# Masked score matmul order on the tensor engine, and the split of the vector engine's adjacency scan into stages

A Trainium2 kernel in raw Bass, reviewed for correctness before it was run.

## The reference

~~~python
import numpy as np
import jax
import jax.numpy as jnp
def _softmax(x, axis=-1):
    return jax.nn.softmax(x, axis=axis)
def _gelu(x):
    return jax.nn.gelu(x, approximate=True)
def _silu(x):
    return jax.nn.silu(x)
def _sigmoid(x):
    return jax.nn.sigmoid(x)
def _layernorm(x, axis=-1, eps=1e-05):
    m = jnp.mean(x, axis=axis, keepdims=True)
    v = jnp.var(x, axis=axis, keepdims=True)
    return (x - m) / jnp.sqrt(v + eps)
def _scatter_add(tgt, idx, src, axis=0):
    return tgt.at[idx].add(src)
def _segment_sum(src, seg, n):
    return jax.ops.segment_sum(src, seg, n)
kernel_name = 'mk_adj_resnorm_d2_adj_r2_2f37e4'
def setup_inputs(seed: int=0):
    np.random.seed(seed)
    _w = jnp.asarray
    def _rec_inputs():
        import jax
        import jax.numpy as jnp
        _gk = jax.random.key(seed)
        x = -0.001003 + 1 * jax.random.normal(jax.random.fold_in(_gk, 1), (6144, 128), jnp.float32)
        _w = (1.0 + jnp.arange(6144, dtype=jnp.float32)) ** (-0.5)
        _w = _w / _w.mean()
        _pij = jnp.clip(0.000325521 * _w[:, None] * _w[None, :], 0.0, 1.0)
        _a = jax.random.uniform(jax.random.fold_in(_gk, 2), (6144, 6144)) < _pij
        adj = _a.astype(jnp.int32)
        return (x, adj)
    x, adj = _rec_inputs()
    def _L0_gnn_setup():
        import jax, jax.numpy as jnp
        import numpy as np
        M = 6144
        N = 6144
        D = 128
        TEMPERATURE = 0.07
        NEG_PAD = jnp.float32(-2 ** 32 + 1)
        key = jax.random.key(seed)
        k1, k2, k3, k4 = jax.random.split(key, 4)
        xx_anchor = jax.random.normal(k1, (M, D), dtype=jnp.float32)
        inp = jax.random.normal(k2, (N, D), dtype=jnp.float32)
        adj = (jax.random.uniform(k3, (M, N)) < 0.002).astype(jnp.int32)
        limit = jnp.sqrt(6.0 / (D + D)).astype(jnp.float32)
        weight = jax.random.uniform(k4, (D, D), minval=-limit, maxval=limit, dtype=jnp.float32)
        return {'xx_anchor': xx_anchor, 'input': inp, 'adj': adj, 'weight': weight}
    _L0_gnn_all = _L0_gnn_setup()
    _L0_gnn_in = {k: v for k, v in _L0_gnn_all.items() if k in ('input', 'weight')}
    del _L0_gnn_all
    def _L1_gnn_setup():
        import jax, jax.numpy as jnp
        import numpy as np
        NEG_INF = -9000000000000000.0
        LEAKY_SLOPE = 0.01
        key = jax.random.key(seed)
        k1, k2, k3, k4 = jax.random.split(key, 4)
        N, F = (4096, 128)
        inp = jax.random.normal(k1, (N, F), dtype=jnp.float32)
        adj = jax.random.randint(k2, (N, N), 0, 2, dtype=jnp.int32)
        gain = 1.414
        limW = gain * np.sqrt(6.0 / (F + F))
        W = jax.random.uniform(k3, (F, F), minval=-limW, maxval=limW, dtype=jnp.float32)
        lima = gain * np.sqrt(6.0 / (2 * F + 1))
        a = jax.random.uniform(k4, (2 * F, 1), minval=-lima, maxval=lima, dtype=jnp.float32)
        return {'input': inp, 'adj': adj, 'W': W, 'a': a}
    _L1_gnn_all = _L1_gnn_setup()
    _L1_gnn_in = {k: v for k, v in _L1_gnn_all.items() if k in ('W', 'a')}
    del _L1_gnn_all
    return {'x': x, 'adj': adj, 'L0_gnn_input': _L0_gnn_in['input'], 'L0_gnn_weight': _L0_gnn_in['weight'], 'L1_gnn_W': _L1_gnn_in['W'], 'L1_gnn_a': _L1_gnn_in['a']}
def reference(x, adj, L0_gnn_input, L0_gnn_weight, L1_gnn_W, L1_gnn_a):
    import jax
    import jax.numpy as jnp
    def _L0_gnn_ref(xx_anchor, input, adj, weight):
        import jax, jax.numpy as jnp
        import numpy as np
        M = 6144
        N = 6144
        D = 128
        TEMPERATURE = 0.07
        NEG_PAD = jnp.float32(-2 ** 32 + 1)
        anchor_adj = jnp.einsum('md,de,ne->mn', xx_anchor, weight, input)
        scores = jnp.where(adj > 0, anchor_adj, NEG_PAD)
        atten = jax.nn.softmax(scores / TEMPERATURE, axis=1)
        return atten @ input
    def _L1_gnn_ref(input, adj, W, a):
        import jax, jax.numpy as jnp
        import numpy as np
        NEG_INF = -9000000000000000.0
        LEAKY_SLOPE = 0.01
        F_ = W.shape[0]
        h = input @ W
        a1, a2 = (a[:F_, 0], a[F_:, 0])
        s1 = h @ a1
        s2 = h @ a2
        e = jax.nn.leaky_relu(s1[:, None] + s2[None, :], negative_slope=LEAKY_SLOPE)
        masked = jnp.where(adj > 0, e, jnp.float32(NEG_INF))
        attention = jax.nn.softmax(masked, axis=1)
        return attention @ h
    x = _layernorm(x + _L0_gnn_ref(x, L0_gnn_input, adj, L0_gnn_weight), axis=-1)
    x = _layernorm(x + _L1_gnn_ref(x, adj, L1_gnn_W, L1_gnn_a), axis=-1)
    return x
_drawn_inputs = setup_inputs
def setup_inputs(seed=0):
    import zlib
    import numpy as np
    out = dict(_drawn_inputs(seed))
    spreads = {}
    factors = {}
    for name, (base, spread) in spreads.items():
        noise = np.random.default_rng([zlib.crc32(name.encode()), seed]).standard_normal(out[name].shape)
        drawn = base * np.exp(spread * noise) if base else spread * noise
        out[name] = jnp.asarray(drawn.astype(out[name].dtype))
    for name, factor in factors.items():
        out[name] = (out[name] * factor).astype(out[name].dtype)
    return out
~~~

## The kernel before

This version passed the check below.

Parts that the change does not touch are left out, as marked.

~~~python
from contextlib import ExitStack, contextmanager
import concourse.bass as bass
from concourse import mybir
P = 128
U = 3
W = 2 * U
SUB = 3
G = SUB * P
PIECES = 12
AHEAD = 3
RING = 3
V_STAGES = ((0, 1), (1, 2), (2, 4), (4, 7), (7, 9))
A_STAGES = ((9, 10), (10, 11), (11, 12))
V_PIECES = V_STAGES[-1][-1]
A_PIECES = PIECES - V_PIECES
TEMPERATURE = 0.07
SLOPE = 0.01
EPS = 1e-5
BIG = 2.0 ** 60
LEAST = -3.0e38
ALU = mybir.AluOpType
ACT = mybir.ActivationFunctionType
AX = mybir.AxisListType
F32 = mybir.dt.float32
BF16 = mybir.dt.bfloat16
I32 = mybir.dt.int32
U32 = mybir.dt.uint32
def graph_attention_kernel(nc, x, xT, adjT, feat, w0, w1, w1T, a, x1_dram, table, masks, out):
    N, D = feat.shape
    NG = N // G
    C = N // P
    PC = C // PIECES
    PER_RING = V_PIECES // RING
    TURNS = C // U
    DEN = D
    COLT, COLTS = D + 1, D + 2
    LATE = 2
    HW = D + 3
    ROWT = D + 3
    WX = D + 4
    PADROW = NG * N
    LOC = C + 2
    scan_src = adjT[0:NG * N, :].rearrange("(g p c) i -> g p c i", c=C, p=P)
    x_rows = x.rearrange("(g s p) d -> g p s d", s=SUB, p=P)
    x1_rows = x1_dram.rearrange("(g s p) d -> g p s d", s=SUB, p=P)
    out_rows = out.rearrange("(g s p) d -> g p s d", s=SUB, p=P)
    table_rows = table.rearrange("(g s p) d -> g p s d", s=SUB, p=P)
    xT_groups = xT.rearrange("d (g i) -> g d i", i=G)
    with ExitStack() as ctx:
        def sb(name, shape, dt=F32):
            return ctx.enter_context(nc.sbuf_tensor(name, shape, dt))
        def pb(name, shape, dt=F32):
            return ctx.enter_context(nc.psum_tensor(name, shape, dt))
        def sem(name):
            return ctx.enter_context(nc.semaphore(name))
        ident = sb("ident", [P, P])
        before = sb("before", [P, P])
        shift = sb("shift", [P, P])
        steps = sb("steps", [P, P])
        ones = sb("ones", [P, P])
        mask_w = sb("mask_w", [P, P], BF16)
        zrow = sb("zrow", [1, 512], BF16)
        big = sb("big", [P, 1])
        iota_s = sb("iota_s", [P, U * P])
        iota_turn = sb("iota_turn", [1, TURNS])
        onesC = sb("onesC", [P, C])
        w0_sb = sb("w0_sb", [P, D])
        w1x = sb("w1x", [P, WX])
        w1T_sb = sb("w1T_sb", [P, D])
        a_sb = sb("a_sb", [P, 2])
        mean0 = sb("mean0", [P, D])
        mean1 = sb("mean1", [P, D])
        scan_buf = sb("scan_buf", [P, RING + 1, PC, G], I32)
        occ = sb("occ", [P, C])
        present = sb("present", [P, C])
        prefix = sb("prefix", [P, C])
        local = sb("local", [P, LOC], BF16)
        offs = sb("offs", [P, 2])
        first = sb("first", [P, 1])
        reached = sb("reached", [P, W * P], BF16)
        place_i = sb("place_i", [P, W], I32)
        place0 = sb("place0", [P, W])
        place = sb("place", [P, W])
        real = sb("real", [P, W])
        rank = sb("rank", [P, W])
        ahead = sb("ahead", [P, W, C], BF16)
        ccol = sb("ccol", [P, W])
        jcol = sb("jcol", [P, W])
        mrow = sb("mrow", [P, W])
        group_row = sb("group_row", [P, 1])
        lists = sb("lists", [P, (NG + 1) * C, 2], I32)
        turn_flags = sb("turn_flags", [1, TURNS])
        turn_n = sb("turn_n", [1, 2])
        turn_sum = sb("turn_sum", [1, 2])
        bounds = sb("bounds", [1, 3 * (NG + 1)], I32)
        idx = sb("idx", [P, U, 2], I32)
        st_feat = sb("st_feat", [P, U, HW])
        st_mask = sb("st_mask", [P, U, G], I32)
        V = sb("V", [P, C * HW])
        F = sb("F", [P, C * G], BF16)
        S = sb("S", [P, C * G])
        kst = sb("kst", [P, U, P])
        kT = sb("kT", [P, U, P])
        fill = sb("fill", [P, U, G], BF16)
        prob = sb("prob", [P, U, G])
        M = sb("M", [P, G])
        mcol = sb("mcol", [P, SUB])
        mrow_t = sb("mrow_t", [P, SUB])
        rterm = sb("rterm", [P, 2, SUB])
        diag = sb("diag", [P, SUB, P])
        xT_sb = sb("xT_sb", [P, 2 * G])
        xres = sb("xres", [P, 2 * G])
        qT = sb("qT", [P, G])
        rden = sb("rden", [P, SUB])
        full = sb("full", [P, 2 * SUB])
        rdf = sb("rdf", [P, SUB])
        empty = sb("empty", [P, 2 * SUB])
        y = sb("y", [P, SUB, D])
        stats = sb("stats", [P, SUB, 6])
        mv = sb("mv", [P, SUB, 2])
        mvs = sb("mvs", [P, NG * SUB, 2])
        rstd = sb("rstd", [P, NG * SUB])
        var = sb("var", [P, NG * SUB])
        half = sb("half", [P, NG * SUB], I32)
        rsq = sb("rsq", [P, NG * SUB])
        shifts = sb("shifts", [P, NG * SUB])
        xn = sb("xn", [P, SUB, D])
        xsum = sb("xsum", [P, NG])
        xmean = sb("xmean", [P, 1])
        hrow = sb("hrow", [P, SUB, HW])
        s1col = sb("s1col", [P, NG * SUB])
        ps_T = pb("ps_T", [P, U, P])
        ps_S = pb("ps_S", [P, U, 512])
        ps_O = pb("ps_O", [P, SUB, D + 1])
        ps_B = pb("ps_B", [P, G])
        ps_L = pb("ps_L", [P, 512])
        ps_X = pb("ps_X", [P, 512])
        s_load = sem("s_load")
        s_feat = sem("s_feat")
        s_ones = sem("s_ones")
        s_const = sem("s_const")
        s_vconst = sem("s_vconst")
        s_wx = sem("s_wx")
        s_w1x = sem("s_w1x")
        s_mean = sem("s_mean")
        s_meanc = sem("s_meanc")
        s_xmean = sem("s_xmean")
        s_scan = [sem(f"s_scan{b}") for b in range(RING)]
        s_piece_v = sem("s_piece_v")
        s_scan_a = sem("s_scan_a")
        s_occ_a = sem("s_occ_a")
        s_occ_free = sem("s_occ_free")
        s_tot = sem("s_tot")
        s_off = sem("s_off")
        s_bound = sem("s_bound")
        s_reach = sem("s_reach")
        s_pick = sem("s_pick")
        s_list = sem("s_list")
        s_small = sem("s_small")
        s_small_free = sem("s_small_free")
        s_apart = sem("s_apart")
        s_idx = sem("s_idx")
        s_gf = [sem(f"s_gf{u}") for u in range(U)]
        s_gm = [sem(f"s_gm{u}") for u in range(U)]
        s_feed = sem("s_feed")
        s_kst = sem("s_kst")
        s_tr = sem("s_tr")
        s_kt = sem("s_kt")
        s_fill = sem("s_fill")
        s_mst = sem("s_mst")
        s_raw = sem("s_raw")
        s_sc = sem("s_sc")
        s_max = sem("s_max")
        s_mT = sem("s_mT")
        s_diag = sem("s_diag")
        s_diag_flat = sem("s_diag_flat")
        s_flat = sem("s_flat")
        s_mb = sem("s_mb")
        s_dif = sem("s_dif")
        s_p = sem("s_p")
        s_pv = sem("s_pv")
        s_pre = sem("s_pre")
# ... lines 183 to 194 left out
        feat_all = S[:, 0:C * D]
        xnT = qT
        diag_flat = xn
        y_all = scan_buf[:, :, :, :].rearrange("p b c i -> p (b c i)")[:, 0:NG * G].bitcast(F32)
# ... lines 199 to 276 left out
        def _(pool):
# ... lines 278 to 281 left out
            nc.gpsimd.memset(hrow[:, :, DEN:DEN + 1], 1.0)
            nc.gpsimd.iota(iota_s[:, :], [[1, U * P]], base=0, channel_multiplier=0, allow_small_or_imprecise_dtypes=True)
            nc.gpsimd.iota(iota_turn[:, :], [[P * U, TURNS]], base=0, channel_multiplier=0,
                           allow_small_or_imprecise_dtypes=True)
            nc.gpsimd.iota(place_i[:, :], [[P, W]], base=0, channel_multiplier=1)
            nc.gpsimd.memset(group_row[:, :], float(-PADROW))
            nc.gpsimd.memset(V[:, :].rearrange("p (r w) -> p r w", w=HW)[:, :, DEN:DEN + 1], 1.0)
            pool.wait_ge(s_ones, 1)
            for target, base, op in ((ident, 0, ALU.is_equal), (before, 0, ALU.is_gt), (shift, -1, ALU.is_equal)):
                nc.gpsimd.affine_select(out=target[:, :], in_=ones[:, :], pattern=[[1, P]], compare_op=op,
                                        fill=0.0, base=base, channel_multiplier=-1)
            nc.gpsimd.affine_select(out=local[:, C:C + 1], in_=ones[:, 0:1], pattern=[[0, 1]], compare_op=ALU.is_gt,
                                    fill=0.0, base=0, channel_multiplier=1).then_inc(s_const, 1)
            def fetch(layer, k, end=None):
                at = listed(pool, k, end)
# ... lines 297 to 339 left out
        def _(act):
# ... lines 341 to 347 left out
            def weights():
# ... lines 349 to 353 left out
                nc.scalar.mul(mean0[:, :], ps_X[:, 0:D], 1.0 / N).then_inc(s_meanc, 1)
            def scan(g, stage, load_next=True):
                if stage == 0:
                    act.wait_ge(s_occ_free, g + 1)
# ... lines 358 to 374 left out
                    act.wait_ge(s_dif, k + 2)
                    for u in range(U):
                        act.wait_ge(s_pv, k * U + u + 1 + C - U)
                        nc.scalar.activation(prob[:, u, :], S[:, bass.ds((slot + u) * G, G)], ACT.Exp,
                                             scale=scale).then_inc(s_p, 1)
            def queries(g):
                act.wait_ge(s_pre, g + 1)
                nc.scalar.copy(qT[:, :], ps_L[:, 0:G]).then_inc(s_q, 1)
            def listed_rounds(g):
                act.wait_ge(s_list, g + 1)
                apart(act)
                return rounds(act, 0, g)
            def scores(lo, hi):
                with act.Fori(lo, hi) as k:
                    slot = ring(act, k)
                    at = listed(act, k)
                    act.wait_ge(s_feed, k * U + 2 * U)
                    nc.scalar.copy(kst[:, :, :],
                                   V[:, bass.ds(slot * HW, U * HW)].rearrange("p (u w) -> p u w", u=U)[:, :, 0:D]
                                   ).then_inc(s_kst, 1)
                    act.wait_ge(s_tr, k + 1)
                    nc.scalar.copy(kT[:, :, :], ps_T[:, :, :]).then_inc(s_kt, 1)
                    act.wait_ge(s_mst, 16 * k + 16)
                    nc.scalar.activation(fill[:, :, :], F[:, bass.ds(slot * G, U * G)].rearrange("p (u i) -> p u i", u=U),
                                         ACT.Relu, scale=-BIG, bias=big[:, 0:1]).then_inc(s_fill, 1)
                    act.wait_ge(s_fill, k + 1)
                    act.dma_start(masks[bass.ds(at, 1), :, :, :].rearrange("t p u i -> (t p) u i"),
                                  fill[:, :, :]).then_inc(s_mst, 16)
                    for u in range(U):
                        act.wait_ge(s_raw, k * U + u + 1)
                        nc.scalar.copy(S[:, bass.ds((slot + u) * G, G)], ps_S[:, u, 0:G]).then_inc(s_sc, 1)
            def new_rows(g):
                act.wait_ge(s_xT, g + 1)
                nc.scalar.activation(xnT[:, :], ps_X[:, 0:G], ACT.Copy,
                                     accum_out=xsum[:, bass.ds(g, 1)]).then_inc(s_xTc, 1)
                act.wait_ge(s_h, g + 1)
                act.wait_ge(s_st, 32 * g + 32)
                hx = ps_X[:, 0:SUB * WX].rearrange("p (s w) -> p s w", s=SUB)
                nc.scalar.copy(hrow[:, :, 0:D], hx[:, :, 0:D])
                nc.scalar.copy(hrow[:, :, COLT:HW], hx[:, :, COLT:HW])
                nc.scalar.copy(s1col[:, bass.ds(g * SUB, SUB)], hx[:, :, ROWT:WX].rearrange("p s o -> p (s o)")
                               ).then_inc(s_hc, 1)
                act.wait_ge(s_hc, g + 1)
                act.dma_start(table_rows[bass.ds(g, 1), :, :, :].rearrange("g p s d -> (g p) s d"),
                              hrow[:, :, :]).then_inc(s_st, 16)
                act.dma_start(x1_rows[bass.ds(g, 1), :, :, :].rearrange("g p s d -> (g p) s d"),
                              xn[:, :, :]).then_inc(s_st, 16)
            def attend1(g):
                lo, hi = rounds(act, 1, g)
                act.wait_ge(s_flat, g + 1)
                with act.Fori(lo, hi) as k:
                    slot = ring(act, k)
                    for u in range(U):
                        nc.scalar.activation(S[:, bass.ds((slot + u) * G, G)], ps_S[:, 0, 0:G], ACT.Identity,
                                             bias=V[:, bass.ds((slot + u) * HW + COLTS, 1)]).then_inc(s_sc, 1)
                exponentials(lo, hi, 1.0)
            def attend0(g, scans, scores_next, first=False, last=False):
                lo, hi = rounds(act, 0, g)
                if scores_next:
                    lo_next, hi_next = listed_rounds(g + 1)
                if not first:
                    new_rows(g - 1)
                if scans:
                    scan(g + AHEAD, 0)
                if scores_next:
                    queries(g + 1)
                exponentials(lo, hi, 1.0 / TEMPERATURE)
                if scans:
                    scan(g + AHEAD, 1)
                if scores_next:
                    scores(lo_next, hi_next)
                if scans:
                    scan(g + AHEAD, 2, load_next=not last)
            for g in range(AHEAD):
                if g == AHEAD - 1:
                    weights()
                    queries(0)
                    scores(*listed_rounds(0))
                for stage in range(len(A_STAGES)):
                    scan(g, stage)
            attend0(0, True, True, first=True)
            with act.Fori(1, NG - AHEAD - 1) as g:
                attend0(g, True, True)
            attend0(NG - AHEAD - 1, True, True, last=True)
            with act.Fori(NG - AHEAD, NG - 1) as g:
                attend0(g, False, True)
            attend0(NG - 1, False, False)
            new_rows(NG - 1)
            act.wait_ge(s_mean, 2)
            nc.scalar.copy(mean1[:, :], ps_X[:, 0:D]).then_inc(s_meanc, 1)
            def store_output(g):
                act.dma_start(out_rows[NG - 1 - g], y_all[:, g * G:(g + 1) * G].rearrange("p (s d) -> p s d", s=SUB)
                              ).then_inc(s_out, 16)
            with act.Fori(0, NG - 1) as g:
                attend1(g)
            act.wait_ge(s_rstd, 1)
            for g in range(NG - LATE):
                for n in range(g * SUB, (g + 1) * SUB):
                    rows = y_all[:, n * D:(n + 1) * D]
                    last = nc.scalar.activation(rows, rows, ACT.Identity, scale=rstd[:, n:n + 1], bias=shifts[:, n:n + 1])
                last.then_inc(s_norm, 1)
                act.wait_ge(s_norm, g + 1)
                store_output(g)
            attend1(NG - 1)
            for g in range(NG - LATE, NG):
                act.wait_ge(s_xn, g + LATE + 1)
                store_output(g)
            act.wait_ge(s_out, 16 * NG)
        @block.tensor
        def _(pe):
            pe.sem_inc(s_pv, C)
            pe.wait_ge(s_const, 1)
            def compact(g):
                pe.wait_ge(s_tot, g + 1)
                count = prefix[:, C - 1:C]
                nc.tensor.matmul(ps_L[:, 0:C], steps[:, :], prefix[:, :], start=True, stop=True)
                nc.tensor.matmul(ps_L[:, C:C + 1], shift[:, :], count, start=True, stop=True)
                nc.tensor.matmul(ps_L[:, C + 1:C + 2], before[:, :], count, start=True, stop=True)
                nc.tensor.matmul(ps_L[:, C + 2:C + 3], ones[:, :], count, start=True, stop=True).then_inc(s_off, 1)
                pe.wait_ge(s_bound, g + 1)
                apart(pe)
                with steps_of(pe, g) as (j, _):
                    pe.wait_ge(s_reach, j + 1)
                    for u in range(W):
                        last = nc.tensor.matmul(ps_L[:, 64 * (u + 1):64 * (u + 1) + LOC],
                                                reached[:, u * P:(u + 1) * P], local[:, :], start=True, stop=True)
                    last.then_inc(s_pick, 1)
            def transpose_maximum(gg):
                pe.wait_ge(s_max, gg + 1)
                for s in range(SUB):
                    last = nc.tensor.transpose(ps_B[:, s * P:(s + 1) * P], M[:, s * P:(s + 1) * P], ident[:, :])
                last.then_inc(s_mT, 1)
            def zero_sums(gg):
                pe.wait_ge(s_O_free, gg + 1)
                nc.tensor.matmul(ps_O[:, :, :].rearrange("p s d -> p (s d)"), zrow[:, 0:P], zrow[:, 0:SUB * (D + 1)],
                                 start=True, stop=False, skip_group_check=True)
            def broadcast(layer, gg):
                if layer == 1:
                    pe.wait_ge(s_diag_flat, gg - NG + 1)
                    nc.tensor.matmul(ps_S[:, 0, 0:G], ones[:, :], diag_flat[:, :, :].rearrange("p s i -> p (s i)"),
                                     start=True, stop=True).then_inc(s_flat, 1)
                pe.wait_ge(s_diag, gg + 1)
                nc.tensor.matmul(ps_B[:, :], ones[:, :], diag[:, :, :].rearrange("p s i -> p (s i)"),
                                 start=True, stop=True).then_inc(s_mb, 1)
            def sums(lo, hi):
                with pe.Fori(lo, hi) as k:
                    slot = ring(pe, k)
                    for u in range(U):
                        pe.wait_ge(s_p, k * U + u + 1)
                        for s in range(SUB):
                            last = nc.tensor.matmul(ps_O[:, s, :], prob[:, u, s * P:(s + 1) * P],
                                                    V[:, bass.ds((slot + u) * HW, D + 1)], start=False, stop=False,
                                                    skip_group_check=True)
                        last.then_inc(s_pv, 1)
                nc.tensor.matmul(ps_O[:, :, :].rearrange("p s d -> p (s d)"), zrow[:, 0:P], zrow[:, 0:SUB * (D + 1)],
                                 start=False, stop=True, skip_group_check=True).then_inc(s_O, 1)
            def queries(g, lists_done):
                pe.wait_ge(s_list, lists_done)
                pe.wait_ge(s_small, 32 * g + 32)
                nc.tensor.matmul(ps_L[:, 0:G], w0_sb[:, :], xT_sb[:, bass.ds((g % 2) * G, G)],
                                 start=True, stop=True).then_inc(s_pre, 1)
            def scores(g, lo, hi):
                pe.wait_ge(s_q, g + 1)
                apart(pe)
                with pe.Fori(lo, hi) as k:
                    pe.wait_ge(s_kst, k + 1)
                    for u in range(U):
                        last = nc.tensor.transpose(ps_T[:, u, :], kst[:, u, :], ident[:, :])
                    last.then_inc(s_tr, 1)
                    pe.wait_ge(s_kt, k + 1)
                    for u in range(U):
                        nc.tensor.matmul(ps_S[:, u, 0:G], kT[:, u, :], qT[:, :], start=True, stop=False)
                        if u == 0:
                            pe.wait_ge(s_fill, k + 1)
                        nc.tensor.matmul(ps_S[:, u, 0:G], mask_w[:, :], fill[:, u, :], start=False, stop=True
                                         ).then_inc(s_raw, 1)
            def new_rows(g):
                pe.wait_ge(s_xn, g + 1)
                for s in range(SUB):
                    last = nc.tensor.transpose(ps_X[:, s * P:(s + 1) * P], xn[:, s, :], ident[:, :])
                last.then_inc(s_xT, 1)
                pe.wait_ge(s_xTc, g + 1)
                for s in range(SUB):
                    last = nc.tensor.matmul(ps_X[:, s * WX:(s + 1) * WX], xnT[:, s * P:(s + 1) * P], w1x[:, :],
                                            start=(s == 0), stop=True, skip_group_check=True)
                last.then_inc(s_h, 1)
            def attend0(g, compacts, scores_next):
                zero_sums(g)
                broadcast(0, g)
                if scores_next:
                    queries(g + 1, g + AHEAD if compacts else NG)
                    lo_next, hi_next = rounds(pe, 0, g + 1)
                sums(*rounds(pe, 0, g))
                if scores_next:
                    scores(g + 1, lo_next, hi_next)
                if scores_next:
                    transpose_maximum(g + 1)
                if compacts:
                    compact(g + AHEAD)
                new_rows(g)
            def attend1(g):
                transpose_maximum(g + NG)
                broadcast(1, g + NG)
                zero_sums(g + NG)
                sums(*rounds(pe, 1, g))
            pe.wait_ge(s_vconst, 1)
            for g in range(AHEAD - 1):
                compact(g)
            pe.wait_ge(s_load, 64)
            nc.tensor.matmul(ps_X[:, 0:2], w1T_sb[:, :], a_sb[:, :], start=True, stop=True).then_inc(s_wx, 1)
            pe.wait_ge(s_w1x, 1)
            pe.wait_ge(s_feat, 16)
            for c in range(C):
                last = nc.tensor.matmul(ps_X[:, 0:D], ones[:, :], feat_all[:, c * D:(c + 1) * D],
                                        start=(c == 0), stop=(c == C - 1))
            last.then_inc(s_mean, 1)
            pe.wait_ge(s_meanc, 1)
            queries(0, AHEAD - 1)
            scores(0, *rounds(pe, 0, 0))
            transpose_maximum(0)
            compact(AHEAD - 1)
            with pe.Fori(0, NG - AHEAD) as g:
                attend0(g, True, True)
            with pe.Fori(NG - AHEAD, NG - 1) as g:
                attend0(g, False, True)
            attend0(NG - 1, False, False)
            pe.wait_ge(s_hc, NG)
            pe.wait_ge(s_xmean, 1)
            nc.tensor.matmul(ps_X[:, 0:D], diag[:, 0, :], w1x[:, 0:D], start=True, stop=True).then_inc(s_mean, 1)
            with pe.Fori(0, NG) as g:
                attend1(g)
        @block.vector
        def _(dve):
            dve.sem_inc(s_piece_v, RING)
            dve.sem_inc(s_occ_free, 1)
            dve.sem_inc(s_small_free, 2)
            dve.sem_inc(s_O_free, 1)
            dve.sem_inc(s_dif, 1)
            nc.vector.memset(turn_sum[:, :], 0.0)
            nc.vector.memset(bounds[:, :], 0)
            nc.vector.memset(w1x[:, DEN:DEN + 1], 0.0)
            dve.wait_ge(s_const, 1)
            nc.vector.tensor_tensor(steps[:, :], ident[:, :], shift[:, :], ALU.subtract)
            nc.vector.tensor_scalar(mask_w[:, :], ident[:, :], -1.0, None, ALU.mult).then_inc(s_vconst, 1)
            def scan(g, stage):
                for n in range(*V_STAGES[stage]):
                    dve.wait_ge(s_scan[n % RING], (g * PER_RING + n // RING) * 16 + 16)
                    nc.vector.tensor_reduce(occ[:, n * PC:(n + 1) * PC], scan_buf[:, n % RING, :, :],
                                            AX.X, ALU.max).then_inc(s_piece_v, 1)
            def compact(g, scans=True):
                dve.drain()
                dve.wait_ge(s_occ_a, g * A_PIECES + A_PIECES)
                nc.vector.tensor_scalar(present[:, :], occ[:, :], 0.0, None, ALU.is_gt).then_inc(s_occ_free, 1)
                dve.drain()
                nc.vector.tensor_tensor_scan(prefix[:, :], onesC[:, :], present[:, :], 0.0, ALU.mult, ALU.add
                                             ).then_inc(s_tot, 1)
                nc.vector.tensor_copy(place[:, :], place0[:, :])
                if scans:
                    scan(g + 1, 0)
                dve.wait_ge(s_off, g + 1)
                nc.vector.tensor_copy(offs[:, :], ps_L[:, C + 1:C + 3])
                nc.vector.tensor_copy(local[:, 0:C], ps_L[:, 0:C])
                nc.vector.tensor_copy(local[:, C + 1:C + 2], ps_L[:, C:C + 1])
                dve.drain()
                nc.vector.tensor_scalar(turn_flags[:, :], iota_turn[:, :], offs[0:1, 1:2], None, ALU.is_lt)
                nc.vector.tensor_copy(first[:, :], offs[:, 0:1])
                dve.drain()
                nc.vector.tensor_reduce(turn_n[:, 0:1], turn_flags[:, :], AX.X, ALU.add)
                nc.vector.tensor_reduce(turn_n[:, 1:2],
                                        turn_flags[:, :].rearrange("o (j t) -> o t j", t=W // U)[:, 0:1, :],
                                        AX.X, ALU.add)
                dve.drain()
                nc.vector.scalar_tensor_tensor(out=turn_sum[:, :], in0=turn_n[:, :], scalar=1.0,
                                               in1=turn_sum[:, :], op0=ALU.max, op1=ALU.add)
                dve.drain()
                nc.vector.tensor_copy(bounds[0:1, bass.ds(g + 1, 1)], turn_sum[:, 0:1])
                nc.vector.tensor_scalar(bounds[0:1, bass.ds((g * -1) + 2 * NG, 1)], turn_sum[:, 0:1], -1.0, None, ALU.mult)
                nc.vector.tensor_copy(bounds[0:1, bass.ds(g + 1 + 2 * (NG + 1), 1)], turn_sum[:, 1:2]
                                      ).then_inc(s_bound, 1)
                if scans:
                    scan(g + 1, 1)
                dve.wait_ge(s_bound, g + 1)
                apart(dve)
                with steps_of(dve, g) as (j, turn):
                    at = dve.snap(turn * U)
                    nc.vector.tensor_scalar(reached[:, 0:U * P], iota_s[:, :], first[:, 0:1], None, ALU.is_ge)
                    nc.vector.tensor_scalar(reached[:, U * P:W * P], iota_s[:, :], float(U * P), first[:, 0:1],
                                            ALU.add, ALU.is_ge).then_inc(s_reach, 1)
                    nc.vector.tensor_scalar(real[:, :], place[:, :], offs[:, 1:2], None, ALU.is_lt)
                    nc.vector.tensor_scalar(first[:, :], first[:, :], float(-W * P), None, ALU.add)
                    dve.wait_ge(s_pick, j + 1)
                    pick = ps_L[:, 64:64 * (W + 1)].rearrange("p (u w) -> p u w", u=W)
                    nc.vector.tensor_tensor(rank[:, :], place[:, :], pick[:, :, C + 1:C + 2].rearrange("p u o -> p (u o)"),
                                            ALU.subtract)
                    dve.drain()
                    nc.vector.tensor_tensor(ahead[:, :, :], pick[:, :, 0:C],
                                            rank[:, :].unsqueeze(2).to_broadcast([P, W, C]), ALU.is_le)
                    nc.vector.tensor_scalar(place[:, :], place[:, :], float(W * P), None, ALU.add)
                    dve.drain()
                    nc.vector.tensor_reduce(ccol[:, :], ahead[:, :, :], AX.X, ALU.add)
                    dve.drain()
                    nc.vector.scalar_tensor_tensor(out=jcol[:, :], in0=pick[:, :, C:C + 1].rearrange("p u o -> p (u o)"),
                                                   scalar=float(C), in1=ccol[:, :], op0=ALU.mult, op1=ALU.add)
                    dve.drain()
                    nc.vector.scalar_tensor_tensor(out=mrow[:, :], in0=jcol[:, :], scalar=group_row[:, 0:1],
                                                   in1=real[:, :], op0=ALU.add, op1=ALU.mult)
                    nc.vector.tensor_scalar(lists[:, bass.ds(at, W), 0], jcol[:, :], float(N - 1), None, ALU.min)
                    dve.drain()
                    nc.vector.tensor_scalar(lists[:, bass.ds(at, W), 1], mrow[:, :], float(PADROW), None, ALU.add)
                dve.drain()
                nc.vector.tensor_scalar(group_row[:, :], group_row[:, :], float(N), None, ALU.add
                                        ).then_inc(s_list, 1)
            def rsqrt(n):
                dve.drain()
                nc.vector.tensor_scalar(half[:, 0:n], var[:, 0:n].bitcast(I32), 1, None, ALU.logical_shift_right)
                dve.drain()
                nc.vector.tensor_scalar(rstd[:, 0:n].bitcast(I32), half[:, 0:n], -1.0, float(0x5F3759DF),
                                        ALU.mult, ALU.add)
                for _ in range(3):
                    dve.drain()
                    nc.vector.tensor_tensor(rsq[:, 0:n], rstd[:, 0:n], rstd[:, 0:n], ALU.mult)
                    dve.drain()
                    nc.vector.scalar_tensor_tensor(out=rsq[:, 0:n], in0=rsq[:, 0:n], scalar=-0.5, in1=var[:, 0:n],
                                                   op0=ALU.mult, op1=ALU.mult)
                    dve.drain()
                    nc.vector.scalar_tensor_tensor(out=rstd[:, 0:n], in0=rsq[:, 0:n], scalar=1.5, in1=rstd[:, 0:n],
                                                   op0=ALU.add, op1=ALU.mult)
                dve.drain()
            def diagonal(target, col):
                return nc.vector.tensor_tensor(target[:, :, :], ident[:, :].unsqueeze(1).to_broadcast([P, SUB, P]),
                                               col.unsqueeze(2).to_broadcast([P, SUB, P]), ALU.mult)
            def attended(layer, g, target):
                dve.wait_ge(s_O, g + layer * NG + 1)
                nc.vector.tensor_scalar(rden[:, :], ps_O[:, :, DEN:DEN + 1].rearrange("p s o -> p (s o)"), 0.5, None,
                                        ALU.max)
                dve.drain()
                nc.vector.reciprocal(rden[:, :], rden[:, :])
                dve.drain()
                nc.vector.tensor_tensor(rdf[:, :], rden[:, :], full[:, bass.ds((g % 2) * SUB, SUB)], ALU.mult)
                dve.drain()
                if layer == 0:
                    dve.wait_ge(s_small, 32 * g + 32)
                else:
                    dve.wait_ge(s_small, 32 * NG + 16 * g + 16)
                    dve.wait_ge(s_meanc, 2)
                for s in range(SUB):
# ... lines 721 to 745 left out
            def greatest_scores(g):
# ... lines 747 to 759 left out
                maximum_ready()
            def attend0(g, scans, scores_next, final=False):
                row_maximum(0, g)
                diagonal(diag, mcol[:, :]).then_inc(s_diag, 1)
# ... lines 764 to 839 left out
            for g in range(AHEAD):
                for stage in range(0 if g == 0 else 2, len(V_STAGES)):
                    scan(g, stage)
                if g == AHEAD - 1:
                    greatest_scores(0)
                compact(g)
            with dve.Fori(0, NG - AHEAD - 1) as g:
                attend0(g, True, True)
            attend0(NG - AHEAD - 1, True, True, final=True)
            with dve.Fori(NG - AHEAD, NG - 1) as g:
                attend0(g, False, True)
            nc.vector.tensor_scalar(bounds[0:1, NG + 1:2 * NG + 2], bounds[0:1, NG + 1:2 * NG + 2], turn_sum[0:1, 0:1],
                                    turn_sum[0:1, 0:1], ALU.add, ALU.add)
            attend0(NG - 1, False, False)
            dve.wait_ge(s_xTc, NG)
            nc.vector.tensor_reduce(xmean[:, :], xsum[:, :], AX.X, ALU.add)
# ... lines 856 to 891 left out
def kernel(**inputs):
# ... lines 893 to 909 left out
    }
    nc = bacc.Bacc("TRN2", target_bir_lowering=False, num_devices=1)
    args = [nc.dram_tensor(f"in_{k}", v.shape, mb.dt.from_np(v.dtype), kind="ExternalInput").ap()
            for k, v in arrays.items()]
    x1_dram = nc.dram_tensor("x1_dram", (n, d), F32, kind="Internal").ap()
    table = nc.dram_tensor("table", (n, d + 3), F32, kind="Internal").ap()
    masks = nc.dram_tensor("masks", (n // G * (n // P // U), P, U, G), BF16, kind="Internal").ap()
    out = nc.dram_tensor("out_x", (n, d), F32, kind="ExternalOutput").ap()
# ... lines 918 to 921 left out
~~~

## The change

In the score loop, the tensor engine now runs one column block ahead. The query-key product of block u+1 is issued before the mask product of block u, so the wait for the mask fill is hidden behind more matmul work. The vector engine's nine scan pieces are also regrouped: one piece moves from each of the third and fourth stages to the following stage. The arithmetic and the totals stay the same; only where the work sits changes.

~~~diff
--- before.py
+++ after.py
@@ -8,9 +8,9 @@
 G = SUB * P
 PIECES = 12
 AHEAD = 3
 RING = 3
-V_STAGES = ((0, 1), (1, 2), (2, 4), (4, 7), (7, 9))
+V_STAGES = ((0, 1), (1, 2), (2, 3), (3, 6), (6, 9))
 A_STAGES = ((9, 10), (10, 11), (11, 12))
 V_PIECES = V_STAGES[-1][-1]
 A_PIECES = PIECES - V_PIECES
 TEMPERATURE = 0.07
@@ -541,14 +541,16 @@
                     for u in range(U):
                         last = nc.tensor.transpose(ps_T[:, u, :], kst[:, u, :], ident[:, :])
                     last.then_inc(s_tr, 1)
                     pe.wait_ge(s_kt, k + 1)
-                    for u in range(U):
-                        nc.tensor.matmul(ps_S[:, u, 0:G], kT[:, u, :], qT[:, :], start=True, stop=False)
-                        if u == 0:
+                    for u in range(U + 1):
+                        if u < U:
+                            nc.tensor.matmul(ps_S[:, u, 0:G], kT[:, u, :], qT[:, :], start=True, stop=False)
+                        if u == 1:
                             pe.wait_ge(s_fill, k + 1)
-                        nc.tensor.matmul(ps_S[:, u, 0:G], mask_w[:, :], fill[:, u, :], start=False, stop=True
-                                         ).then_inc(s_raw, 1)
+                        if u > 0:
+                            nc.tensor.matmul(ps_S[:, u - 1, 0:G], mask_w[:, :], fill[:, u - 1, :], start=False, stop=True
+                                             ).then_inc(s_raw, 1)
             def new_rows(g):
                 pe.wait_ge(s_xn, g + 1)
                 for s in range(SUB):
                     last = nc.tensor.transpose(ps_X[:, s * P:(s + 1) * P], xn[:, s, :], ident[:, :])
~~~

## The check

The check is the build for the chip, then a run in the instruction-level simulator with its race detector on. The run must end, and the outputs must be finite and agree with the reference within bounds. The ways it can end:

A. it passes
B. a data race: two accesses to the same memory (SBUF, PSUM or DRAM) that nothing orders, a PSUM bank conflict among them
C. a semaphore race: a wait that different increments can meet, or an increment or clear that is not ordered with a wait and can change what the wait sees
D. deadlock or hang: instructions wait on each other for ever, whether the build finds the cycle, the simulator stops, or the run times out
E. NaN or inf turns up in an output or on the way
F. wrong values: finite, but they differ from the reference by more than the check allows
G. a read of memory that was never written or still holds another tile's data, or an access out of bounds
H. the build refuses the kernel: no space, an operand or instruction that the hardware rules do not allow, or a check of the builder such as low-precision accumulation
I. the chip stops the program with an error

## The review, before the run

**Order of the score matmuls.** With U = 3, the new loop emits QK0; QK1, wait `s_fill`, mask0; QK2, mask1; mask2. Each block gets one `start=True` and one `stop=True` matmul, in that order. At u = 3 the guard `if u < U` skips the product, so nothing is indexed out of range.

**PSUM groups.** Up to two groups are now open at once. `ps_S` is `[P, U, 512]` fp32, so each u occupies 2 KiB, which is one bank. The Trainium skill's "PSUM — Partial Sum Buffer" page says a starting matmul clears the written bits only in its own bank, over the quadrants it writes. QK1 therefore cannot clear block 0's bits before mask0 adds to it. The eight banks are 1 for `ps_T`, 3 for `ps_S`, and 1 each for `ps_O`, `ps_B`, `ps_L` and `ps_X`. This assumes each tensor is bank-aligned, which the earlier version needed as well.

**Reuse of `ps_S` across trips.** This is the real question, because QK1 no longer follows `pe.wait_ge(s_fill, k + 1)`.
- The earlier readers are ScalarE's copies `S[...] <- ps_S[:, u, 0:G]` in trip k-1.
- They precede ScalarE's `kst` copy (`s_kst`) and `kT` copy (`s_kt`) of trip k in one in-order queue. PE waits for both before QK0.
- QK0 already relied on this ordering for bank 0, and it covers banks 1 and 2 equally.
- In the visible code, layer 0 has no other reader of `ps_S`. PE waits on no VectorE semaphore in this loop in either version.

**Bank conflict within a trip.** ScalarE reads bank u only after `s_raw >= k * U + u + 1`, which is mask u's completion. While it reads bank 0, PE writes banks 2 and 1. While it reads bank 1, PE writes bank 2.

**Counts.** `s_raw` still rises by 3 per trip, in block order. `s_fill` is still awaited once, before the first read of `fill`.

**SBUF operands.**
- `kT` is rewritten only after the next `s_tr`, which follows all QK matmuls in PE order.
- `fill` is rewritten after ScalarE has seen all three `s_raw` counts and `s_mst`.
- `qT` is unchanged, behind `s_q`.

**Cycle among engines.** QK1 and QK2 need only `kT` and `qT`. ScalarE produces `fill` after `s_tr` and its own DMA, never after `s_raw` of the same trip. No cycle is added.

**Scan stages.** The ranges 0–1, 1–2, 2–3, 3–6, 6–9 cover pieces 0 to 8 once and in order.
- `V_PIECES` is still 9, `A_PIECES` 3 and `PER_RING` 3. The wait `(g * PER_RING + n // RING) * 16 + 16` and the nine `s_piece_v` increments per group are unchanged.
- Stages 0 and 1, which `compact` runs for the next group, are the same. The preamble still runs 0–4 for group 0 and 2–4 afterwards.
- `compact` drains and waits for `s_occ_a` before it reads `occ`, so moving reductions later cannot leave a piece unwritten.

**Least trusted place.** The loader of the V pieces is not shown. Piece 3 moves from stage 2 to 3, so the load of piece 6 is released later. Piece 6 moves from stage 3 to 4, so the next group's piece 0 is released later. A deadlock would need another load queued behind one of these that VectorE awaits between the two stages. If other loads sit at group boundaries, the last load, piece 8, needs piece 5 consumed, and that is stage 3 both before and after.

**Numerics.** Each bank adds the same two products in the same order, and the maximum over pieces is unaffected.

Chances: A 0.87, B 0.03, C 0.01, D 0.04, E 0.005, F 0.02, G 0.005, H 0.015, I 0.005.

Forecast: A

## The result

The version passed the check.

## Which parts matter

Each of these was run through the same check:

- the change without its part at lines 12 to 12 (from `V_STAGES = ((0, 1), (1, 2), (2, 4), (4, 7), (7, 9))`) of the kernel before: passed the check
- the change without its part at lines 545 to 550 (from `for u in range(U):`) of the kernel before: passed the check

## Why

**What the runs settle.** The full change passed. It also passed with only the matmul reorder, and with only the new `V_STAGES`. Each part therefore holds alone, and neither compensates for the other. The mechanisms below are read from the code; each slip named is not run.

**Reuse of `ps_S` over trips.** This is the riskiest place, because QK1, the first matmul into block 1, no longer follows `pe.wait_ge(s_fill, k + 1)`. QK2 still does.
- The earlier readers are the copies `S[...] <- ps_S[:, u, 0:G]` that ScalarE issues at the end of trip k-1.
- ScalarE then issues the `kst` copy and the `kT` copy of trip k. It is an in-order engine.
- PE passes `pe.wait_ge(s_kt, k + 1)` before any query-key matmul, so all three old reads are behind it.
- `s_kt` already carried block 0 in the version before. There the wait on `s_fill` was extra cover for blocks 1 and 2; now block 1 has lost it.

**Two open groups.** The order is QK0, QK1, mask0, QK2, mask1, mask2, so up to two accumulation groups are open at a time.
- `ps_S = pb("ps_S", [P, U, 512])` gives each block 512 fp32 words, which is 2048 bytes or one bank.
- `start=True` on QK1 clears written bits in its own bank only, so mask0 still adds to QK0.
- Slip: a stride of `G` = 384 words (1536 bytes) would start block 1 inside block 0's bank. QK1's start would clear block 0's bits, and mask0 would overwrite the product. Block 1 would also cross a bank edge.

**When ScalarE reads.** `s_raw` stays on the mask matmul, so count k·3+u+1 means that block u is complete.
- While ScalarE reads block 0, PE writes blocks 2 and 1. While it reads block 1, PE writes block 2.
- Slip: an increment on the query-key matmul would let ScalarE read a bank that the mask matmul still has to write.

**Counts over the loop.** `range(U + 1)` makes four passes. The guards give three query-key matmuls (u = 0, 1, 2) and three mask matmuls (u = 1, 2, 3), so `s_raw` rises by 3.
- Slip: `range(U)` would drop mask2. In trip 0 the count would stop at 2. ScalarE's wait for 3 stands before its trip-1 `kst` copy, and PE's trip-1 wait for `s_kst` = 2 stands at the head of its loop body. ScalarE would wait for a third increment that never comes, so a second trip would hang.

**`fill` and `kT`.** The one wait at u = 1 precedes mask0, the first matmul that reads `fill`. In this loop ScalarE rewrites `fill` and `kT` after it has met all three `s_raw` counts of the trip before.
- Slip: putting the wait at u = 2 would let mask0 read `fill` unordered with its write.

**Scan stages.** The ranges still cover pieces 0 to 8 once and in order, and `V_STAGES[-1][-1]` is still 9. Hence `PER_RING` = 3, and every wait value `(g * PER_RING + n // RING) * 16 + 16` is as before.
- Stage 3 takes pieces 3, 4 and 5, which use the ring slots of 0, 1 and 2. Those belong to stages 0 to 2, so they are reduced first. Stage 4 takes 6, 7 and 8, whose slots held 3, 4 and 5 of stage 3.
- Slip: a gap such as (2, 3), (4, 6) would leave one piece unreduced, while `V_PIECES` would still be 9.

**Not settled.** The loader's lines, most of VectorE's `attend0` and `greatest_scores` are left out. That nothing there closes a cycle or touches `ps_S` unordered rests on the passing runs. No run shows whether either part saves time.

## On a chip

The pass does not show a gain in time, nor how the chip behaves when ScalarE reads one `ps_S` bank while PE writes another. The Trainium skill's "PSUM — Partial Sum Buffer" page reports accesses to different banks running clean on trn2, so the code's bank-per-block layout favours the chip; this kernel was not run on one.

## The review in hindsight

The forecast was right. The deciding step was "Reuse of `ps_S` across trips". It noticed that QK1 had lost the cover of `s_fill`, then found the order that remains: last reads of trip k-1, `kst` copy, `kT` copy, `s_kt`. The point that bank 0 already lived on that order alone turned a suspicion into a closed one.

The count of two open groups against one bank per block closed the other real risk.

Two arguments could have been tighter. For `kT`, the review cites `s_tr` and PE's order; ScalarE has by then also met all three `s_raw` counts, which is direct evidence that the matmuls ended. On the scan, it traced which loads are released later but did not list the slot chain for the new stages: 3, 4, 5 after 0, 1, 2, and 6, 7, 8 after 3, 4, 5. That chain shows that VectorE reduces the old piece in each ring slot before it waits for the new one. The remaining chance on D belonged to lines that are left out, and the review said so.

## What to carry to other kernels

When a matmul is hoisted above a wait, list everything that wait ordered, including the reuse of the output bank by the next trip, and find the line that still orders each item. When groups that each begin with their own `start=True` are interleaved, check that those open together lie in different banks or quadrants and that the completion increment stays on the last matmul of each group. For a loop shifted by one, count the matmuls and increments per trip; for regrouped ranges, check that they cover every piece once and that the slot each piece reuses is freed earlier.
